# A change to a kernel

A Trainium2 kernel in raw Bass. Each change is traced through the code before it is run; then its result is given, and at the end why.

## The inputs

From the reference program:

~~~python
kernel_name = 'mk_seq_postln_d1_jaxref_r4_9d5e8f'
~~~

The reference program's inputs, by name, type and shape:

~~~text
L0_attn_hidden_states: float32 [1, 2048, 512]
L0_attn_Wq: float32 [512, 2048]
L0_attn_bq: float32 [2048]
L0_attn_Wcmp: float32 [512, 1]
L0_attn_bcmp: float32 [1]
L0_attn_Wk: float32 [512, 128]
L0_attn_bk: float32 [128]
L0_attn_Wv: float32 [512, 128]
L0_attn_bv: float32 [128]
L0_attn_Wlk: float32 [512, 2048]
L0_attn_blk: float32 [2048]
L0_attn_Wlv: float32 [512, 2048]
L0_attn_blv: float32 [2048]
L0_attn_qn_w: float32 [128]
L0_attn_kn_w: float32 [128]
L0_attn_Wo: float32 [2048, 512]
L0_attn_bo: float32 [512]
L0_ffn_gate_w: float32 [16, 512]
L0_ffn_expert_bias: float32 [16]
L0_ffn_w1: float32 [16, 512, 352]
L0_ffn_w2: float32 [16, 352, 512]
L0_ffn_w3: float32 [16, 512, 352]
L0_ffn_sw1: float32 [512, 704]
L0_ffn_sw2: float32 [704, 512]
L0_ffn_sw3: float32 [512, 704]
~~~

## The kernel

This version passes the check below. Parts that the changes do not touch are left out, as marked.

~~~python
from contextlib import ExitStack
import numpy as np
import concourse.bass as bass
from concourse import mybir
F32 = mybir.dt.float32
F32R = mybir.dt.float32r
BF16 = mybir.dt.bfloat16
I32 = mybir.dt.int32
U32 = mybir.dt.uint32
ALU = mybir.AluOpType
ACT = mybir.ActivationFunctionType
AX = mybir.AxisListType
P = 128
S = 2048
HID = 512
KC = HID // P
NH = 16
D = 128
NT = S // P
RATIO = 4
C = S // RATIO
CB = C // P
EPT = P // RATIO
TOPK = 8
ROT = D // 4
CH = 512
NCH = S // CH
TPC = CH // P
EPS = 1e-6
LN_EPS = 1e-5
NEG = -1e30
FLOOR = -1e29
TAKEN = 3e38
INTER = 352
HB = 3
E = 16
NSH = 2
EG = 4
G = E // EG
PICK = 4
PICK_G = 2
MAXT = PICK * NT + E + 2
EARLY = NCH - 1
RING = 4
QUARTERS = 4
# ... lines 46 to 54 stand in the diff
    if isinstance(count, int) and count <= 0:
        return
    eng.wait_ge(sem, count)
def build(nc, t):
    ctx = ExitStack()
    with ctx:
        def sb(name, shape, dt=F32, stack=ctx):
            return stack.enter_context(nc.sbuf_tensor(name, shape, dt))
        def sem(name, stack=ctx):
            return stack.enter_context(nc.semaphore(name))
        bank = [ctx.enter_context(nc.psum_tensor(f"bank{i}", [P, CH], F32)) for i in range(8)]
        rows = sb("acc", [P, NT, ROW])
        acc = rows[:, :, 0:HID]
        ident = sb("ident", [P, P])
        xs = nc.dram_tensor("slots_in", [MAXT * P, ROW], F32, kind="Internal").ap()
        ys = nc.dram_tensor("slots_out", [MAXT * P, HID], F32, kind="Internal").ap()
        zero_sem = sem("slots_zeroed")
        zero_count = 16 * (MAXT // 2 + (MAXT - PICK * NT) // 2)
        norm1 = (sb("ln1_mv", [P, NT, 2]), sb("ln1_rstd", [P, NT]), sb("ln1_bias", [P, NT]), sb("ln1_stats", [P, 4, 6]))
        att = ExitStack()
        with att:
            attention(nc, t, bank, acc, ident, norm1, (xs, ys), zero_sem, zero_count,
                      lambda n, s, d=F32: sb(n, s, d, att), lambda n: sem(n, att), sb)
        feed_forward(nc, t, bank, rows, ident, xs, ys, [(zero_sem, zero_count)],
                     sb, sem)
def attention(nc, t, bank, acc, ident, norm1, slots_dram, zero_sem, zero_count, sb, sem, sb_for):
    xhi = sb("xT_hi", [P, KC, S], F32R)
    xlo = sb("xT_lo", [P, KC, S], F32R)
    rope = sb("rope_tables", [P, NT, 3 * P])
    qk_hi = sb("qk_hi", [P, 4 + CB, P], F32R)
    qk_lo = sb("qk_lo", [P, 4 + CB, P], F32R)
    ck_hi, ck_lo = (w[:, 4:4 + CB, :].rearrange("p b d -> p (b d)") for w in (qk_hi, qk_lo))
    cv = sb("cv", [P, CB, D])
    band = sb("band", [P, 3 * P])
    diag = sb("diag", [P, EPT])
    bqk = sb("bqk", [P, 2, 2 * D])
    blv = sb("blv", [P, 2])
    bo = sb("bo", [P, HID])
    wraw = sb("wraw", [P, 3, KC, D])
    whi = [sb("whi0", [P, KC, 3 * D], F32R)]
    wlo = [sb("wlo0", [P, KC, 3 * D], F32R)]
    bias_rows = nc.dram_tensor("bias_rows", [NH, 2 * D], F32, kind="Internal").ap()
# ... lines 97 to 101 left out
    with s1:
        compress(nc, t, bank, xhi, xlo, acc, ident, rope, band, diag, ck_hi, ck_lo, cv, bqk, blv, bo, wraw, whi, wlo,
                 bias_rows, (w_in, b_in, blv_in, w_high, w_low, bo_in), lambda n, s, d=F32: sb_for(n, s, d, s1),
                 lambda n: once.append(nc.alloc_semaphore(name=n)) or once[-1])
    heads(nc, t, bank, xhi, xlo, acc, ident, norm1, slots_dram, zero_sem, zero_count, rope, band, diag, qk_hi, qk_lo, cv,
# ... lines 107 to 109 left out
def compress(nc, t, bank, xhi, xlo, acc, ident, rope, band, diag, ck_hi, ck_lo, cv, bqk, blv, bo, wraw, whi, wlo,
# ... lines 111 to 155 left out
    with nc.Block() as block:
        @block.sync
        def _(sp):
            for c in range(NCH):
                sp.dma_start(acc[:, c * TPC:(c + 1) * TPC, :],
# ... lines 161 to 219 left out
        def _(pe):
            def turn(c):
                pe.wait_ge(x_in[c], 16)
                for k in range(KC):
# ... lines 224 to 227 left out
                    for i in range(TPC):
                        mm = pe.transpose(bank[4 + k][:, i * P:(i + 1) * P], acc[:, c * TPC + i, k * P:(k + 1) * P],
# ... lines 230 to 253 left out
            for b in range(CB):
# ... lines 255 to 257 left out
                for j in range(TPC):
                    n = b * TPC + j
                    mm = pe.matmul(bank[b][:, :], spread[:, n, :], acc[:, n, :], start=(j == 0), stop=(j == TPC - 1))
# ... lines 261 to 315 left out
        def _(dve):
            dve.memset(ones[:, :], 1.0)
            dve.wait_ge(cmp_in, 48)
            for n in range(NT):
# ... lines 320 to 322 left out
                dve.scalar_tensor_tensor(product[:, n % 2, :], acc[:, n, :], 1.0, wcmp[:, :], ALU.mult, ALU.mult,
                                         accum_out=logit[:, n:n + 1]).then_inc(logits, 1)
            dve.wait_ge(logits, NT)
            dve.tensor_scalar(logit[:, :], logit[:, :], bcmp[:, 0:1], None, ALU.add).then_inc(wstep, 1)
# ... lines 327 to 334 left out
            dve.tensor_reduce(gsum[:, :], w4, AX.X, ALU.add).then_inc(wstep, 1)
# ... lines 336 to 345 left out
            def x_lows(c):
                for k in range(KC):
                    dve.wait_ge(x_high, c * KC + k + 1)
                    part = slice(c * CH, (c + 1) * CH)
                    dve.tensor_tensor(xlo[:, k, part], bank[4 + k][:, :], xhi[:, k, part].bitcast(F32),
                                      ALU.subtract).then_inc(x_low, 1)
            x_lows(0)
            for c in range(NCH):
# ... lines 354 to 357 left out
                part = rope[:, c * TPC:(c + 1) * TPC, :]
                weights = nw[:, :, 0:2 * ROT].unsqueeze(1).to_broadcast([P, TPC, 2, 2 * ROT])
                dve.tensor_tensor(part[:, :, 0:2 * P].rearrange("p n (g d) -> p n g d", g=2)[:, :, :, 0:2 * ROT],
                                  turned_tile[:, :, 0:1, :].to_broadcast([P, TPC, 2, 2 * ROT]), weights, ALU.mult)
                dve.tensor_tensor(part[:, :, 2 * P:3 * P].rearrange("p n (g d) -> p n g d", g=2),
# ... lines 363 to 373 left out
            dve.scalar_tensor_tensor(turned[0:ROT, :], b_kproj[ROT:2 * ROT, :], bk[ROT:2 * ROT, 0:1],
                                     sin_end[ROT:2 * ROT, :], ALU.add, ALU.mult)
            dve.scalar_tensor_tensor(turned[ROT:2 * ROT, :], b_kproj[0:ROT, :], bk[0:ROT, 0:1],
                                     sin_end[0:ROT, :], ALU.add, ALU.mult).then_inc(consts, 1)
            dve.scalar_tensor_tensor(ckT[:, :], b_kproj[:, :], bk[:, 0:1], cos_end[:, :],
                                     ALU.add, ALU.mult).then_inc(consts, 1)
            dve.wait_ge(consts, 3)
            dve.tensor_tensor(ckT[0:2 * ROT, :], ckT[0:2 * ROT, :], turned[:, :], ALU.add).then_inc(consts, 1)
            dve.wait_ge(kssq, 1)
            dve.tensor_scalar(ms[:, :], b_kssq[:, 0:CB], 1.0 / D, EPS, ALU.mult, ALU.add).then_inc(kms, 1)
            x_lows(3)
            dve.wait_ge(vproj, 1)
            dve.tensor_tensor(cv[:, :, :], b_vproj[:, :].rearrange("p (b d) -> p b d", b=CB),
                              bv[:, :].unsqueeze(1).to_broadcast([P, CB, D]), ALU.add)
# ... lines 388 to 394 left out
def heads(nc, t, bank, xhi, xlo, acc, ident, norm1, slots_dram, zero_sem, zero_count, rope, band, diag, qk_hi, qk_lo, cv,
# ... lines 396 to 429 left out
    xs, ys = slots_dram
# ... lines 431 to 450 left out
    class At:
        def __init__(self, i, j, first, last):
            self.live = not (first and j < 0) and not (last and j >= STEPS)
# ... lines 454 to 462 left out
    def steps(i, first=False, last=False):
        for j in range(-2 if first else 0, STEPS + (8 if last else 0)):
            yield lambda off, j=j: At(i, j + off, first, last)
# ... lines 466 to 472 left out
    def compressed(a):
        at = 2 * P if in_one(a.tile) else 0
        return b_score[a.two][:, at:at + width(a.tile)]
    def local(a):
        return (b_score[a.two] if in_one(a.tile) else b_local)[:, local_cols(a.tile)]
    def pe_scores(pe, a):
        n, tile, w = a.n, a.tile, width(a.tile)
        q = (qk_hi[:, a.two, :], qk_lo[:, a.two, :])
        def keys(first, count):
            return tuple(x[:, :, :].rearrange("p s d -> p (s d)")[:, first * P:first * P + count] for x in (qk_hi, qk_lo))
# ... lines 483 to 485 left out
        if in_one(tile):
            first = 2 if tile else 3
            dst = b_score[a.two][:, (first - 2) * P:2 * P + w]
            three_products(pe, dst, q, keys(first, (4 - first) * P + w), True, True).then_inc(s_sc, 1)
# ... lines 490 to 517 left out
    def pe_context(pe, a):
# ... lines 519 to 525 left out
        for m, (val, pt) in enumerate(parts):
# ... lines 527 to 535 left out
    def pe_pair(pe, i, **ends):
        for at in steps(i, **ends):
            for off, stage in ((0, pe_scores), (-2, pe_turn), (2, pe_qkv), (1, pe_qkT), (-2, pe_context), (-3, pe_out)):
                if at(off).live:
                    stage(pe, at(off))
    def dve_acc(dve, a):
# ... lines 542 to 544 left out
        dve.tensor_tensor(acc[:, a.tile, :], acc[:, a.tile, :], b_out[:, :], ALU.add).then_inc(s_acc, 1)
    def dve_ctx(dve, a):
        dve.wait_ge(s_ctxh, a.n + 1)
        dve.scalar_tensor_tensor(clo[:, a.two, :], b_ctx[:, 0:P], blv[:, a.par:a.par + 1], chi[:, a.two, :].bitcast(F32),
                                 ALU.add, ALU.subtract).then_inc(s_ctxl, 1)
    def dve_select(dve, a):
# ... lines 551 to 557 left out
        dve.tensor_tensor(ending, ending, diag[:, :], ALU.add).then_inc(s_top, 1)
# ... lines 559 to 561 left out
        dve.tensor_tensor_reduce(pl[:, lc], local(a), mask, 1.0, NEG, ALU.add, ALU.max,
# ... lines 563 to 574 left out
    def dve_nat(dve, a):
# ... lines 576 to 578 left out
        dve.tensor_tensor(nat[:, a.two, :, 0:P], b_qkv[:, 0:2 * D].rearrange("p (g d) -> p g d", g=2),
                          bqk[:, a.par, :].rearrange("p (g d) -> p g d", g=2), ALU.add).then_inc(s_nat, 1)
# ... lines 581 to 600 left out
    def dve_pair(dve, i, **ends):
        for at in steps(i, **ends):
            for off, stage in ((-4, dve_acc), (-3, dve_ctx), (0, dve_select), (2, dve_nat),
                               (1, dve_qk_low), (0, dve_keep)):
                if at(off).live:
                    stage(dve, at(off))
            a = at(0)
            if a.live and at(NT).live and a.tile == WO_AT + 1:
                dve_wo(dve, a.head + 1, 1 - a.par)
            for off, stage in ((-7, dve_ln_bias), (-6, dve_ln_eps), (-5, dve_ln_mean), (-4, dve_ln_stats)):
                if at(off).final:
                    stage(dve, at(off))
    def dve_ln_stats(dve, a):
        dve.wait_ge(s_acc, a.n + 1)
        dve.bn_stats(ln_stats[:, a.tile % 4, :], acc[:, a.tile, :]).then_inc(s_lnst, 1)
# ... lines 616 to 618 left out
    def dve_ln_eps(dve, a):
        dve.wait_ge(s_lnmv, a.tile + 1)
        dve.tensor_scalar(ln_rstd[:, a.tile:a.tile + 1], ln_mv[:, a.tile, 1:2], LN_EPS, None, ALU.add).then_inc(s_lneps, 1)
# ... lines 622 to 625 left out
    def act_ln(act, a):
        act.wait_ge(s_lnb, a.tile + 1)
        act.activation(acc[:, a.tile, :], acc[:, a.tile, :], ACT.Identity, bias=ln_bias[:, a.tile:a.tile + 1],
# ... lines 629 to 680 left out
    def act_pair(act, i, **ends):
        for at in steps(i, **ends):
            for off, stage in ((-3, act_ctx), (-2, act_probT), (1, act_scale_keys), (0, act_exp), (1, act_qkT), (2, act_v), (2, act_squares)):
                if at(off).live:
                    stage(act, at(off))
            a = at(0)
            if a.live and at(NT).live:
# ... lines 688 to 691 left out
            if at(-7).final:
                act_ln(act, at(-7))
# ... lines 694 to 700 left out
    def pool_rope(pool, a):
# ... lines 702 to 710 left out
        part = roped[:, a.two, :, 0:2 * ROT].rearrange("p g (s d) -> p g s d", s=2)
        swapped = cross[:, :, :].rearrange("p g (s d) -> p g s d", s=2)[:, :, ::-1, :]
        pool.tensor_tensor(part, part, swapped, ALU.add).then_inc(s_rope, 1)
# ... lines 714 to 716 left out
    def pool_bo(pool, tile):
        if tile == 0:
            pool.wait_ge(bo_in, 16)
        pool.tensor_tensor(acc[:, tile, :], acc[:, tile, :], bo[:, :], ALU.add).then_inc(s_bo, 1)
# ... lines 721 to 724 left out
    def pool_pair(pool, i, **ends):
        for at in steps(i, **ends):
            for off, stage in ((-1, pool_prob), (2, pool_rope), (2, pool_rstd)):
                if at(off).live:
                    stage(pool, at(off))
            a = at(0)
            if a.live and isinstance(a.head, int) and a.head == 0:
                pool_bo(pool, a.tile)
            if a.live and at(NT).live and a.tile - 1 in W_AT:
                pool_weights(pool, a.head + 1, 1 - a.par, W_AT.index(a.tile - 1))
            if at(-6).final:
                pool_ln_rstd(pool, at(-6))
    NP = NH // 2
    with nc.Block() as block:
        @block.sync
        def _(sp):
# ... lines 741 to 753 left out
            def zero(n, dst, parts):
                part = dst.shape[1] // parts
                sp.dma_start(dst[n * 2 * P:(n + 1) * 2 * P, :].rearrange("(p a) (b d) -> p (a b) d", a=2, b=parts),
                             zeros[:, 0:part].unsqueeze(1).to_broadcast([P, 2 * parts, part])).then_inc(zero_sem, 16)
# ... lines 758 to 769 left out
            for n in range(PICK * NT // 2, MAXT // 2):
                zero(n, ys, 4)
# ... lines 772 to 778 left out
        def _(pe):
            for i in range(NP):
                pe_pair(pe, i, first=i == 0, last=i == NP - 1)
        @block.vector
        def _(dve):
            dve_wo(dve, 0, 0)
            for i in range(NP):
                dve_pair(dve, i, first=i == 0, last=i == NP - 1)
        @block.scalar
        def _(act):
            act_wo(act, 0, 0)
            act.wait_ge(s_const, 2)
            for i in range(NP):
                act_pair(act, i, first=i == 0, last=i == NP - 1)
        @block.gpsimd
        def _(pool):
# ... lines 795 to 799 left out
            for i in range(NP):
                pool_pair(pool, i, first=i == 0, last=i == NP - 1)
def feed_forward(nc, t, bank, rows, ident, xs, ys, zeroed, sb_in, sem_in):
    whole = ExitStack()
    def sb(name, shape, dt=F32, stack=whole):
        return sb_in(name, shape, dt, stack)
    def sem(name, stack=whole):
        return sem_in(name, stack)
    with whole:
        slots = sb("slots", [P, NT, PICK], U32)
# ... lines 810 to 821 left out
        s_pick = [sem(f"picks_added{j}") for j in range(2)]
        acc = rows[:, :, 0:HID]
        front(nc, t, bank, rows, ident, xs, zeroed, slots, tile_expert, first_tile, neghalf, x, x_in,
              ring_hi, ring_lo, staged, s_piece, sb, sem)
        routed(nc, t, bank, acc, ident, xs, ys, slots, tile_expert, first_tile, x, x_in, ring_hi, ring_lo, staged,
               s_piece, s_pick, sb, sem)
        combine(nc, t, bank, acc, ident, ys, slots, mv, rstd, neghalf, stats, ring_hi, ring_lo, s_pick, sb, sem)
def quarter(q):
    return slice(q * WCOLS // QUARTERS, (q + 1) * WCOLS // QUARTERS)
def three_products(pe, out, hi_lo_w, hi_lo_x, first, last):
    (wh_, wl_), (xh_, xl_) = hi_lo_w, hi_lo_x
    pe.matmul(out, wl_, xh_, start=first, stop=False)
    pe.matmul(out, wh_, xl_, start=False, stop=False)
    return pe.matmul(out, wh_, xh_, start=False, stop=last)
def w13_cols(w, k):
    at = (w * KC + k) * INTER
    return at, at + INTER
def w2_cols(b):
    at = 2 * KC * INTER + b * HID
    return at, at + HID
def gather_add(pool, acc, ys, slots, s_pick, b):
    if b >= 2:
        pool.wait_ge(s_pick[b % 2], 16 * TPC * (b // 2))
    k, c = BATCHES[b]
    for n in range(c * TPC, (c + 1) * TPC):
        pool.indirect_dma_start(acc[:, n, :], None, ys[:, :],
                                bass.IndirectOffsetOnAxis(ap=slots[:, n, k:k + 1], axis=0),
                                bounds_check=MAXT * P - 1, oob_is_err=False,
                                compute_op=ALU.add).then_inc(s_pick[b % 2], 16)
def front(nc, t, bank, rows, ident, xs, zeroed, slots, tile_expert, first_tile, neghalf, x, x_in,
          whi, wlo, staged, s_piece, sb, sem):
    acc = rows[:, :, 0:HID]
# ... lines 854 to 859 left out
    st = ExitStack()
    with st:
# ... lines 862 to 888 left out
        g_in, w_in, s_turned, s_raw, s_gl, s_lgc, s_gb, s_sig, s_r, s_pick, s_count, s_slots = (sem(n, st) for n in (
# ... lines 890 to 892 left out
        s_xt, s_xhi, s_xlo, s_u1, s_u3, s_silu, s_u3c, s_hhi, s_dn, s_y, s_yadd = (sem(n, st) for n in (
# ... lines 894 to 898 left out
        b_logits, b_u1, b_u3, b_y = bank[1], bank[2], bank[3], bank[4:8]
        b_count, b_load = bank[0][:, 0:NT * E], bank[0][:, NT * E:NT * E + E]
        def x_bank(c, k):
            return b_y[k] if c == 0 else bank[k % 2]
# ... lines 903 to 934 left out
        with nc.Block() as block:
            @block.sync
            def _(sp):
# ... lines 938 to 951 left out
                for c in range(NCH):
                    sp.wait_ge(s_scat[c], 16 * TPC * PICK)
                sp.dma_start(x[:, :], xs[P:2 * P, :]).then_inc(x_in, 16)
            @block.tensor
            def _(pe):
                def gate_turn(i):
                    c, k = divmod(i, KC)
                    wait_for(pe, s_raw, i - KC + 1)
                    for j in range(TPC):
                        mm = pe.transpose(b_y[k][:, j * P:(j + 1) * P], acc[:, c * TPC + j, k * P:(k + 1) * P], ident[:, :])
# ... lines 962 to 975 left out
                def turn(c, k):
# ... lines 977 to 982 left out
                    for i in range(TPC):
                        mm = pe.transpose(x_bank(c, k)[:, i * P:(i + 1) * P], acc[:, c * TPC + i, k * P:(k + 1) * P],
                                          ident[:, :])
                    mm.then_inc(s_xt, 1)
                def up(c, q):
# ... lines 988 to 998 left out
                    for w, dst, done in ((0, b_u1, s_u1), (1, b_u3, s_u3)):
                        if w:
                            wait_hid(pe, m - 1)
                        for k in range(KC):
                            at = w13_cols(w, k)[0] + b * P
                            mm = three_products(pe, dst[0:rows, :],
                                                (whi[:, seq_slot(s), at:at + rows], wlo[:, seq_slot(s), at:at + rows]),
                                                (xhi[:, k, :], xlo[:, k, :]), k == 0, k == KC - 1)
                        mm.then_inc(done, 1)
                def down(c, q):
# ... lines 1009 to 1013 left out
                    for i in range(TPC):
# ... lines 1015 to 1017 left out
                        mm = three_products(pe, b_y[i][:, :], (hhi[0:rows, m % 2, cols], hlo[0:rows, m % 2, cols]),
                                            (whi[0:rows, seq_slot(s), lo_:hi_], wlo[0:rows, seq_slot(s), lo_:hi_]),
                                            q == 0, q == NB - 1)
                        if q == NB - 1:
                            mm.then_inc(s_y, 1)
                    if q < NB - 1:
                        mm.then_inc(s_dn, 1)
                def counts():
                    pe.wait_ge(s_pick, 1)
# ... lines 1027 to 1047 left out
                for c in range(EARLY):
                    up(c, 0)
                    for q in range(1, NB):
                        up(c, q)
                        more = q == NB - 1 and c + 1 < EARLY
# ... lines 1053 to 1063 left out
            def _(act):
                def gate_raw(i):
                    act.wait_ge(s_turned, i + 1)
                    wait_for(act, s_gl, i - RAWS + 1)
                    act.copy(raw[:, i % RAWS, :], b_y[i % KC][:, :]).then_inc(s_raw, 1)
# ... lines 1069 to 1076 left out
                done = 0
                for i in range(NCH * KC):
                    gate_raw(i)
                    if i >= 7 and i % 2:
                        piece_high(done)
                        done += 1
# ... lines 1083 to 1087 left out
                while done < 2 * QUARTERS:
                    piece_high(done)
                    done += 1
                for c in range(EARLY):
                    for q in range(NB):
# ... lines 1093 to 1100 left out
                        more = q == NB - 1 and c + 1 < EARLY
# ... lines 1102 to 1105 left out
                        if q == 1:
                            wait_for(act, s_y, c * TPC)
# ... lines 1108 to 1113 left out
                        for _ in range(2):
                            if done < PIECES:
                                piece_high(done)
                                done += 1
            @block.gpsimd
            def _(pool):
# ... lines 1120 to 1136 left out
                for n in range(NT):
                    for k in range(PICK):
                        pool.indirect_dma_start(xs[:, :], bass.IndirectOffsetOnAxis(ap=slots[:, n, k:k + 1], axis=0),
                                                rows[:, n, :], None, bounds_check=MAXT * P - 1,
                                                oob_is_err=False).then_inc(s_scat[n // TPC], 16)
                    if n % 2:
                        pool.wait_ge(s_scat[n // TPC], 16 * PICK * (n % TPC + 1))
                for c in range(NCH):
                    pool.wait_ge(s_scat[c], 16 * TPC * PICK)
            @block.vector
            def _(dve):
# ... lines 1148 to 1152 left out
                def running(x, bufs, view):
                    shift = 1
                    while shift < E:
                        y = bufs[0]
                        then(dve.tensor_tensor(view(y, 0), view(x, 0), view(x, shift), ALU.add))
# ... lines 1158 to 1180 left out
                then(dve.tensor_tensor(choice[:, :, :], sig[:, :, :], ebias[:, :].unsqueeze(1).to_broadcast([P, NT, E]),
                                       ALU.add))
# ... lines 1183 to 1185 left out
                for o in range(G):
                    other = gbest[:, :, o:o + 1]
                    if o + 1 < G:
                        then(dve.tensor_tensor(cmp[:, :, o + 1:G], other.to_broadcast([P, NT, G - o - 1]),
                                               gbest[:, :, o + 1:G], ALU.is_ge))
                        then(dve.tensor_tensor(grank[:, :, o + 1:G], grank[:, :, o + 1:G], cmp[:, :, o + 1:G], ALU.add))
                    if o:
                        then(dve.tensor_tensor(cmp[:, :, 0:o], other.to_broadcast([P, NT, o]), gbest[:, :, 0:o], ALU.is_gt))
                        then(dve.tensor_tensor(grank[:, :, 0:o], grank[:, :, 0:o], cmp[:, :, 0:o], ALU.add))
# ... lines 1195 to 1198 left out
                then(dve.tensor_scalar(grank[:, :, :], grank[:, :, :], -1.0, -NEG, ALU.add, ALU.mult))
                then(dve.tensor_tensor(c4, c4, gm, ALU.add))
# ... lines 1201 to 1204 left out
                limit = best[:, :, PICK - 1:PICK].to_broadcast([P, NT, E])
# ... lines 1206 to 1208 left out
                then(dve.tensor_reduce(csum[:, :], cmp[:, :, :], AX.X, ALU.add))
                then(dve.tensor_scalar(csum[:, :], csum[:, :], -1.0, float(PICK), ALU.mult, ALU.add))
# ... lines 1211 to 1214 left out
                then(dve.tensor_tensor(by_tile(ties, 0), cmp[:, :, :], choice[:, :, :], ALU.add))
                picked = by_tile(ties, 0)
                dve.tensor_copy(pickedb[:, :, :], picked).then_inc(s_pick, 1)
                then(dve.tensor_tensor(sig[:, :, :], sig[:, :, :], picked, ALU.mult))
                then(dve.tensor_reduce(csum[:, :], sig[:, :, :], AX.X, ALU.add))
# ... lines 1220 to 1227 left out
                then(dve.tensor_reduce(load[:, :], by16[:, :, :], AX.X, ALU.add))
# ... lines 1229 to 1231 left out
                then(dve.scalar_tensor_tensor(upto[:, :], total, 1.0, load[:, :], ALU.add, ALU.subtract))
                then(dve.tensor_scalar(load[:, :], upto[:, :], float(P), None, ALU.mult))
                then(dve.tensor_tensor(slotf[:, :, :], within, load[:, :].unsqueeze(1).to_broadcast([P, NT, E]), ALU.add))
                dve.nop().then_inc(s_count, 1)
                halves = (choice, cmp)
                for k in range(PICK):
                    then(dve.scalar_tensor_tensor(halves[k % 2][:, :, :], place, float(k + 1), slotf[:, :, :],
                                                  ALU.is_equal, ALU.mult))
                    then(dve.tensor_reduce(slot4[:, :, k:k + 1], halves[k % 2][:, :, :], AX.X, ALU.add))
                dve.tensor_copy(slots[:, :, :], slot4[:, :, :]).then_inc(s_slots, 1)
                def first_tiles():
                    then(dve.tensor_scalar(load[:, :], total, 1.0, None, ALU.add))
                    then(dve.tensor_copy(first_tile[:, E:E + 1], load[:, E - 1:E]))
                    then(dve.tensor_copy(first_tile[:, 0:E], upto[:, :]))
                    then(dve.tensor_tensor(byt[:, :, :], ramp[:, :].unsqueeze(2).to_broadcast([P, MAXT, E]),
                                           upto[:, :].unsqueeze(1).to_broadcast([P, MAXT, E]), ALU.is_ge))
                    then(dve.tensor_reduce(texp[:, :], byt[:, :, :], AX.X, ALU.add))
                    then(dve.tensor_scalar(texp[:, :], texp[:, :], -1.0, 0.0, ALU.add, ALU.max))
                    then(dve.tensor_copy(tile_expert[:, :], texp[:, :]))
                def add_shared(c):
                    dve.wait_ge(s_scat[c], 16 * TPC * PICK)
                    for i in range(TPC):
                        n = c * TPC + i
                        dve.wait_ge(s_y, n + 1)
                        dve.tensor_tensor(acc[:, n, :], acc[:, n, :], b_y[i][:, :], ALU.add).then_inc(s_yadd, 1)
                for m in range(POOL_BLOCKS, EARLY * NB):
                    c, q = divmod(m, NB)
                    more = q == NB - 1 and c + 1 < EARLY
                    hidden(dve, m)
                    if more:
                        x_low(c + 1, 0)
                        x_low(c + 1, 1)
                    hidden_low(dve, m)
                    if more:
                        x_low(c + 1, 2)
                        x_low(c + 1, 3)
                    if c and q == 0:
                        add_shared(c - 1)
                    if c == 1 and q == 3:
                        first_tiles()
                add_shared(EARLY - 1)
def routed(nc, t, bank, acc, ident, xs, ys, slots, tile_expert, first_tile, x, x_in, whi, wlo, staged, s_piece, s_pick,
           sb, sem):
    st = ExitStack()
    with st:
        xhi = sb("xshi", [P, KC, P], F32R, st)
        xlo = sb("xslo", [P, KC, P], F32R, st)
        gate = sb("sgate", [P, INTER], F32, st)
        hid = sb("shid", [P, INTER], F32, st)
# ... lines 1281 to 1287 stand in the diff
        s_share = sem("slot_share_copied", st)
        s_hi, s_w, s_xt, s_u1, s_u3, s_ht, s_dn, s_xhi, s_silu, s_hhi, s_y, s_xlo, s_h, s_hlo = (
            sem(n, st) for n in ("w_high", "w_ready", "m_xt", "m_up1", "m_up3", "m_ht", "m_down",
                                 "m_xhi", "m_silu", "m_hhi", "m_y", "m_xlo", "m_h", "m_hlo"))
        b_xt, b_ht, b_u1, b_u3, b_dn = bank[0], bank[1], bank[2], bank[3], bank[4]
        LAST = E + NSH - 1
        def first_of(eng, e):
            return eng.value_load(first_tile[0:1, e:e + 1], min_val=e + 1, max_val=MAXT - 2)
        def staged_in(eng, f, q):
            if f == 1:
                eng.wait_ge(s_piece[q], 16 * 4)
            else:
                eng.wait_ge(st_in[q], 16 * (f - 1))
        def flat(w):
            return w[:, :, :].rearrange("p s c -> p (s c)")
        with nc.Block() as block:
            @block.sync
            def _(sp):
                for f in range(2, LAST + 1):
                    for q in range(QUARTERS):
                        sp.wait_ge(s_w, (f - 1) * QUARTERS + q + 1)
                        sp.dma_start(staged[:, quarter(q)], t["wexp"][f, :, quarter(q)]).then_inc(st_in[q], 16)
            @block.gpsimd
            def _(pool):
                pool.memset(spare[:, :], 0.0).then_inc(s_w, QUARTERS)
                for f in range(1, LAST + 1):
                    if f >= RING:
                        free_at = first_of(pool, f - RING + 1)
                        pool.wait_ge(s_dn, free_at)
                        pool.tensor_tensor(spare[:, 0:1], spare[:, 1:2], spare[:, 1:2], ALU.add)
                    for q in range(QUARTERS):
                        done = (f - 1) * QUARTERS + q + 1
                        staged_in(pool, f, q)
                        pool.tensor_copy(whi[:, f % RING, quarter(q)], staged[:, quarter(q)]).then_inc(s_hi, 1)
# ... lines 1322 to 1327 stand in the diff
            @block.tensor
            def _(pe):
                def turn(g):
                    pe.wait_ge(x_in, g * 16)
                    if not isinstance(g, int):
                        pe.wait_ge(s_xlo, g - 1)
                    for k in range(KC):
                        mm = pe.transpose(b_xt[:, k * P:(k + 1) * P], x[:, k * P:(k + 1) * P], ident[:, :])
                    mm.then_inc(s_xt, 1)
                def up(g, w, slot):
                    if w == 0:
                        pe.wait_ge(s_xlo, g)
                    else:
                        pe.wait_ge(s_h, g)
                    dst = (b_u1, b_u3)[w][:, 0:INTER]
                    for k in range(KC):
                        lo_, hi_ = w13_cols(w, k)
                        mm = three_products(pe, dst, (xhi[:, k, :], xlo[:, k, :]),
                                            (whi[:, slot, lo_:hi_], wlo[:, slot, lo_:hi_]), k == 0, k == KC - 1)
                    mm.then_inc((s_u1, s_u3)[w], 1)
                def turn_hidden(g):
                    pe.wait_ge(s_h, g)
                    for b in range(HB):
                        rows = hb_rows(b)
                        mm = pe.transpose(b_ht[0:rows, b * P:(b + 1) * P], hid[:, b * P:b * P + rows], ident[:, :])
                    mm.then_inc(s_ht, 1)
                def down(g):
                    e = pe.value_load(tile_expert[0:1, bass.ds(g - 1, 1)], min_val=0, max_val=E - 1)
                    at = pe.snap((e % RING) * WCOLS)
                    pe.wait_ge(s_hlo, g)
                    for b in range(HB):
                        rows = hb_rows(b)
                        cols = bass.ds(at + w2_cols(b)[0], HID)
                        mm = three_products(pe, b_dn[:, :], (hhi[0:rows, b, :], hlo[0:rows, b, :]),
                                            (flat(whi)[0:rows, cols], flat(wlo)[0:rows, cols]), b == 0, b == HB - 1)
                    mm.then_inc(s_dn, 1)
                turn(1)
                for e in range(E):
                    pe.wait_ge(s_w, (e + 1) * QUARTERS)
                    with pe.Fori(first_of(pe, e), first_of(pe, e + 1)) as g:
                        up(g, 0, e % RING)
                        turn_hidden(g)
# ... lines 1370 to 1372 left out
                end = first_of(pe, E)
# ... lines 1374 to 1376 left out
            def _(act):
# ... lines 1378 to 1389 left out
                def y_store(g):
                    r = act.snap((g - 1) * P)
                    act.wait_ge(s_dn, g)
                    act.wait_ge(y_out, g * 16)
                    act.copy(y[:, :], b_dn[:, :]).then_inc(s_y, 1)
                    act.wait_ge(s_y, g)
                    act.dma_start(ys[bass.ds(r, P), :], y[:, :]).then_inc(y_out, 16)
                x_high(1)
                load(2)
                end = first_of(act, E)
# ... lines 1400 to 1409 left out
            def _(dve):
# ... lines 1411 to 1414 left out
                def h_low(g):
# ... lines 1416 to 1419 left out
                    dve.tensor_tensor(hlo[0:rows, 2, :], b_ht[0:rows, 2 * P:3 * P],
                                      hhi[0:rows, 2, :].bitcast(F32), ALU.subtract).then_inc(s_hlo, 1)
                def slot_share(g):
                    dve.wait_ge(s_h, g)
                    dve.wait_ge(x_in, g * 16)
                    e = dve.value_load(tile_expert[0:1, bass.ds(g, 1)], min_val=0, max_val=E - 1)
                    col = dve.snap(e + HID)
                    dve.tensor_copy(share[:, :], x[:, bass.ds(col, 1)]).then_inc(s_share, 1)
                dve.memset(hid[:, :], 0.0).then_inc(s_h, 1)
                dve.memset(y[:, :], 0.0).then_inc(y_out, 16)
                slot_share(1)
                x_low(1)
                end = first_of(dve, E)
                with dve.Fori(1, end) as g:
                    h_low(g)
                    dve.wait_ge(s_silu, g)
                    dve.wait_ge(s_u3, g)
                    dve.wait_ge(s_share, g)
                    dve.scalar_tensor_tensor(hid[:, :], gate[:, :], share[:, 0:1], b_u3[:, 0:INTER],
                                             ALU.mult, ALU.mult).then_inc(s_h, 1)
                    slot_share(g + 1)
                    x_low(g + 1)
                h_low(end)
def combine(nc, t, bank, acc, ident, ys, slots, mv, rstd, neghalf, stats, whi, wlo, s_pick, sb, sem):
    st = ExitStack()
    with st:
        NB = NSH * HB
        LATE = EARLY * TPC
        spare_hi = whi[:, 2, :]
        xhi, xlo = (spare_hi[:, j * KC * CH:(j + 1) * KC * CH].rearrange("p (k c) -> p k c", k=KC) for j in range(2))
        hhi, hlo = (wlo[:, j, 0:NB * CH].rearrange("p (b c) -> p b c", b=NB) for j in (2, 3))
        gate = [sb(f"late_gate{i}", [P, CH], F32, st) for i in range(2)]
        hid = [sb("late_hid", [P, CH], F32, st)] * 2
        s_st, s_mv, s_eps, s_pow, s_done, s_store = (sem(x, st) for x in (
            "ln2_stats", "ln2_mv", "ln2_eps", "ln2_pow", "ln2_done", "ln2_store"))
        s_xt, s_xhi, s_xlo, s_up, s_silu, s_hid, s_hhi, s_hlo, s_y, s_late = (sem(x, st) for x in (
            "late_xt", "late_xhi", "late_xlo", "late_up", "late_silu", "late_hid", "late_hhi", "late_hlo", "late_y",
            "late_added"))
        s_bias = sem("ln2_bias", st)
        b_y = (bank[6], bank[7], bank[0], bank[1])
        def slot(s):
            return (E + s) % RING
        def added(eng, c):
            b = BATCHES.index((PICK - 1, c))
# ... lines 1464 to 1470 stand in the diff
                for k in range(KC):
                    wait_for(pe, s_xlo, k - 1)
                    for i in range(TPC):
                        mm = pe.transpose(bank[k % 2][:, i * P:(i + 1) * P], acc[:, LATE + i, k * P:(k + 1) * P],
                                          ident[:, :])
                    mm.then_inc(s_xt, 1)
                pe.wait_ge(s_xlo, KC)
                for q in range(NB):
                    s, b = divmod(q, HB)
                    rows = hb_rows(b)
                    wait_for(pe, s_hid, q - 1)
                    for w in range(2):
                        for k in range(KC):
                            at = w13_cols(w, k)[0] + b * P
                            mm = three_products(pe, bank[2 + 2 * w + q % 2][0:rows, :],
                                                (whi[:, slot(s), at:at + rows], wlo[:, slot(s), at:at + rows]),
                                                (xhi[:, k, :], xlo[:, k, :]), k == 0, k == KC - 1)
                    mm.then_inc(s_up, 1)
                for i in range(TPC):
                    cols = slice(i * P, (i + 1) * P)
                    for q in range(NB):
                        if i == 0:
                            pe.wait_ge(s_hlo, q + 1)
                        s, b = divmod(q, HB)
                        rows = hb_rows(b)
                        lo_, hi_ = w2_cols(b)
                        mm = three_products(pe, b_y[i][:, :], (hhi[0:rows, q, cols], hlo[0:rows, q, cols]),
                                            (whi[0:rows, slot(s), lo_:hi_], wlo[0:rows, slot(s), lo_:hi_]),
                                            q == 0, q == NB - 1)
                    mm.then_inc(s_y, 1)
            @block.scalar
            def _(act):
                for k in range(KC):
                    act.wait_ge(s_xt, k + 1)
                    act.copy(xhi[:, k, :], bank[k % 2][:, :]).then_inc(s_xhi, 1)
                def silu(q):
                    rows = hb_rows(q % HB)
                    act.wait_ge(s_up, q + 1)
# ... lines 1509 to 1515 stand in the diff
                for q in range(NB):
                    rows = hb_rows(q % HB)
                    act.wait_ge(s_hid, q + 1)
# ... lines 1519 to 1532 stand in the diff
                                       ALU.pow).then_inc(s_pow, 1)
# ... lines 1534 to 1564 stand in the diff
                    dve.tensor_tensor(hlo[0:rows, q, :], hid[q % 2][0:rows, :], hhi[0:rows, q, :].bitcast(F32),
                                      ALU.subtract).then_inc(s_hlo, 1)
                for k in range(KC):
                    dve.wait_ge(s_xhi, k + 1)
                    dve.tensor_tensor(xlo[:, k, :], bank[k % 2][:, :], xhi[:, k, :].bitcast(F32),
# ... lines 1570 to 1596 stand in the diff
    import concourse.bacc as bacc
    from concourse.bass_utils import run_bass_kernel_spmd as run
    a = {n.replace("L0_attn_", "").replace("L0_ffn_", "f_"): np.ascontiguousarray(x) for n, x in inputs.items()}
    x = a["hidden_states"][0]
    def by_head(w):
        return w.reshape(KC, P, NH, D).transpose(2, 1, 0, 3).reshape(NH, P, KC * D)
    wh = np.concatenate([
        by_head(a["Wq"]), by_head(a["Wlk"]), by_head(a["Wlv"]),
        a["bq"].reshape(NH, D, 1), a["blk"].reshape(NH, D, 1),
        np.broadcast_to(a["blv"].reshape(NH, 1, D), (NH, P, D)),
    ], axis=2)
    w1 = np.concatenate([a["f_w1"], a["f_sw1"].reshape(HID, NSH, INTER).transpose(1, 0, 2)])
    w3 = np.concatenate([a["f_w3"], a["f_sw3"].reshape(HID, NSH, INTER).transpose(1, 0, 2)])
    w2 = np.concatenate([a["f_w2"], a["f_sw2"].reshape(NSH, INTER, HID)])
    ne = E + NSH
    w2 = np.concatenate([w2, np.zeros((ne, HB * P - INTER, HID), np.float32)], axis=1)
    w13 = np.stack([w1, w3], axis=1).reshape(ne, 2, KC, P, INTER).transpose(0, 3, 1, 2, 4).reshape(ne, P, -1)
    wexp = np.concatenate([w13, w2.reshape(ne, HB, P, HID).transpose(0, 2, 1, 3).reshape(ne, P, -1)], axis=2)
    inv = np.float32(1.0) / np.float32(10000.0) ** (np.arange(ROT, dtype=np.float32) * np.float32(2.0 / (2 * ROT)))
    ang = np.arange(S, dtype=np.float32)[None, :] * inv.astype(np.float32)[:, None]
    cos, sin = np.cos(ang).astype(np.float32), np.sin(ang).astype(np.float32)
    cos_t = np.concatenate([cos, cos, np.ones((P - 2 * ROT, S), np.float32)])
    sin_t = np.concatenate([sin, -sin, sin, -sin])
    q, k = np.arange(P)[:, None], np.arange(2 * P)[None, :]
    sel = np.stack([(k[:, :P] == j * EPT + q // RATIO).astype(np.float32) for j in range(TPC)], axis=1)
    rel = q + P - k
    band = np.where((rel >= 0) & (rel <= P), 0.0, NEG).astype(np.float32)
    diag = np.where(np.arange(EPT)[None, :] * RATIO + RATIO - 1 <= q, 0.0, NEG).astype(np.float32)
    arrays = {
        "x": x, "sel": sel, "Wcmp": a["Wcmp"].reshape(1, HID), "bcmp": a["bcmp"].reshape(1, 1), "Wk": a["Wk"], "Wv": a["Wv"],
        "norm_w": np.stack([a["kn_w"], a["qn_w"], np.concatenate([a["kn_w"][:2 * ROT], a["qn_w"][:2 * ROT]])], axis=1), "bk": a["bk"].reshape(D, 1), "bv": a["bv"].reshape(1, D),
        "bo": a["bo"].reshape(1, HID), "wh": wh, "Wo": a["Wo"], "gateT": a["f_gate_w"].T,
        "ebias": a["f_expert_bias"].reshape(1, E), "wexp": wexp,
        "tri": np.stack([np.triu(np.ones((P, P), np.float32), 1), np.ones((P, P), np.float32)], axis=1),
        "ramp": np.arange(MAXT, dtype=np.float32).reshape(1, MAXT),
        "ident": np.eye(P, dtype=np.float32), "cos": cos_t, "sin": sin_t, "band": band, "diag": diag,
    }
    arrays = {n: np.ascontiguousarray(v) for n, v in arrays.items()}
    nc = bacc.Bacc("TRN2", target_bir_lowering=False, num_devices=1)
    t = {n: nc.dram_tensor(f"in_{n}", v.shape, F32, kind="ExternalInput").ap() for n, v in arrays.items()}
    out = nc.dram_tensor("out", [1, S, HID], F32, kind="ExternalOutput").ap()
# ... lines 1638 to 1641 left out
~~~

## The check

Each version is built for the chip and then run in the instruction-level simulator with its race detector on. The run must end, and the outputs must be finite and agree with the reference within bounds. A version can fail by a data race, a semaphore race, a deadlock, NaN or inf, wrong values, a read of memory that it has not written, or a refusal by the build. The simulator fills memory that was never written with NaN and refuses most reads of bytes that still belong to an earlier tile. The race detector takes semaphore waits and drains, with what follows from them, as order. Queue order serves between TensorE's matmuls and transposes, except in the row-tile case below; on another engine it does not order a compute instruction's write after an earlier compute instruction's read, whatever the distance. It also counts as data races, when nothing orders them, two engines on one PSUM bank and 32-partition quadrant, reads included; two matmuls from different row tiles of one tiling mode into one bank and quadrant; and two Pool instructions in which different Q7 cores both read or both write the same 16 partitions, the cores being counted from each operand's start partition. A wait on an engine's compute instruction covers its earlier compute instructions. Most reads of SBUF or PSUM bytes last written under another tensor's name are refused, padding included.

## Change 1, to the kernel above

~~~diff
--- before.py
+++ after.py
@@ -46,9 +46,9 @@
 WCOLS = 2 * KC * INTER + HB * HID
 HEAD_COLS = 3 * KC * D + 2 + D
 ROW = HID + E
-BATCHES = ([(k, c) for k in range(3) for c in range(EARLY)]
-           + [(3, 0), (0, 3), (3, 1), (1, 3), (3, 2), (2, 3), (3, 3)])
-AHEAD = 0
+BATCHES = ([(0, c) for c in range(EARLY)]
+           + [(1, 0), (1, 1), (1, 2), (0, 3), (2, 0), (2, 1), (1, 3), (2, 2), (3, 0), (2, 3), (3, 1), (3, 3), (3, 2)])
+AHEAD = EARLY
 def hb_rows(b):
     return min(P, INTER - b * P)
 def wait_for(eng, sem, count):
@@ -1281,7 +1281,7 @@
         hhi = sb("shhi", [P, HB, P], F32R, st)
         hlo = sb("shlo", [P, HB, P], F32R, st)
         y = sb("yslot", [P, HID], F32, st)
-        spare = sb("spare", [P, 4], F32, st)
+        spare = sb("spare", [P, 5], F32, st)
         share = sb("slot_share", [P, 1], F32, st)
         st_in = [sem(f"staged_in{q}", st) for q in range(QUARTERS)]
         y_out = sem("yslot_out", st)
@@ -1322,6 +1322,13 @@
                         pool.wait_ge(s_hi, done)
                         pool.tensor_tensor(wlo[:, f % RING, quarter(q)], staged[:, quarter(q)],
                                            whi[:, f % RING, quarter(q)].bitcast(F32), ALU.subtract).then_inc(s_w, 1)
+                def stored_through(e):
+                    pool.wait_ge(y_out, first_of(pool, e + 1) * 16 + 16)
+                    at = E - e
+                    pool.tensor_tensor(spare[:, at:at + 1], spare[:, 1:2], spare[:, 1:2], ALU.add)
+                stored_through(E - PICK)
+                for b in range(AHEAD):
+                    gather_add(pool, acc, ys, slots, s_pick, b)
                 end = first_of(pool, E)
                 pool.wait_ge(y_out, end * 16 + 16)
                 pool.wait_ge(x_in, end * 16 + 16)
@@ -1464,7 +1471,7 @@
             eng.wait_ge(s_pick[b % 2], 16 * TPC * (b // 2 + 1))
         def norms(n):
             return slice(n, n + TPC) if n < LATE else slice(n, n + 1)
-        STARTS = [*range(0, LATE, TPC), *range(LATE, NT)]
+        ORDER = [0, TPC, *range(LATE, NT), 2 * TPC]
         with nc.Block() as block:
             @block.tensor
             def _(pe):
@@ -1509,7 +1516,7 @@
                     act.activation(gate[q % 2][0:rows, :], bank[2 + q % 2][0:rows, :], ACT.Silu).then_inc(s_silu, 1)
                 def normed(j):
                     act.wait_ge(s_bias, j + 1)
-                    for n in range(*norms(STARTS[j]).indices(NT)):
+                    for n in range(*norms(ORDER[j]).indices(NT)):
                         act.activation(acc[:, n, :], acc[:, n, :], ACT.Identity, bias=mv[:, n, 1:2],
                                        scale=rstd[:, n:n + 1]).then_inc(s_done, 1)
                 silu(0)
@@ -1519,14 +1526,12 @@
                     act.copy(hhi[0:rows, q, :], hid[q % 2][0:rows, :]).then_inc(s_hhi, 1)
                     if q + 1 < NB:
                         silu(q + 1)
-                    if q >= 4:
-                        normed(q - 4)
-                for j in range(2, len(STARTS)):
+                for j in range(len(ORDER)):
                     normed(j)
             @block.gpsimd
             def _(pool):
                 def power(j):
-                    part = norms(STARTS[j])
+                    part = norms(ORDER[j])
                     size = len(range(*part.indices(NT)))
                     pool.wait_ge(s_eps, j + 1)
                     pool.tensor_tensor(rstd[:, part], rstd[:, part], neghalf[:, 0:1].to_broadcast([P, size]),
@@ -1534,31 +1539,30 @@
                 pool.wait_ge(s_xhi, KC)
                 pool.wait_ge(s_xlo, KC)
                 for b in range(AHEAD, len(BATCHES)):
-                    if b == len(BATCHES) - 1:
-                        pool.wait_ge(s_pick[(b - 1) % 2], 16 * TPC * ((b - 1) // 2 + 1))
                     gather_add(pool, acc, ys, slots, s_pick, b)
-                    if b == len(BATCHES) - 3:
-                        power(0)
-                for j in range(1, len(STARTS)):
+                for j in range(len(ORDER)):
                     power(j)
             @block.vector
             def _(dve):
+                done = [0]
                 def moments(n):
+                    done[0] += 1
                     dve.bn_stats(stats[:, n % 2, :], acc[:, n, :]).then_inc(s_st, 1)
-                    dve.wait_ge(s_st, n + 1)
+                    dve.wait_ge(s_st, done[0])
                     dve.bn_aggr(mv[:, n, :], stats[:, n % 2, :]).then_inc(s_mv, 1)
                 def shifted(j):
-                    part = norms(STARTS[j])
-                    dve.wait_ge(s_mv, part.stop)
+                    part = norms(ORDER[j])
+                    dve.wait_ge(s_mv, done[0])
                     dve.tensor_scalar(rstd[:, part], mv[:, part, 1], LN_EPS, None, ALU.add).then_inc(s_eps, 1)
                 def less_mean(j):
-                    part = norms(STARTS[j])
+                    part = norms(ORDER[j])
                     dve.wait_ge(s_pow, j + 1)
                     dve.scalar_tensor_tensor(mv[:, part, 1], mv[:, part, 0], -1.0, rstd[:, part],
                                              ALU.mult, ALU.mult).then_inc(s_bias, 1)
                 def late_block(q):
                     rows = hb_rows(q % HB)
                     dve.wait_ge(s_silu, q + 1)
+                    wait_for(dve, s_hlo, q)
                     dve.tensor_tensor(hid[q % 2][0:rows, :], gate[q % 2][0:rows, :], bank[4 + q % 2][0:rows, :],
                                       ALU.mult).then_inc(s_hid, 1)
                     dve.wait_ge(s_hhi, q + 1)
@@ -1570,27 +1574,25 @@
                                       ALU.subtract).then_inc(s_xlo, 1)
                 for q in range(NB):
                     late_block(q)
-                    if q % 2 == 0:
-                        added(dve, q // 2)
-                    moments(2 * q)
-                    moments(2 * q + 1)
-                    if q % 2:
-                        shifted(q // 2)
-                    if q >= 3 and q % 2:
-                        less_mean(q // 2 - 1)
-                added(dve, EARLY)
-                for n in range(LATE, NT):
-                    dve.wait_ge(s_y, n - LATE + 1)
-                    dve.tensor_tensor(acc[:, n, :], acc[:, n, :], b_y[n - LATE][:, :], ALU.add).then_inc(s_late, 1)
-                    dve.wait_ge(s_late, n - LATE + 1)
-                    moments(n)
-                    shifted(n - LATE + EARLY)
-                    less_mean(n - LATE + EARLY - 1)
-                less_mean(len(STARTS) - 1)
+                for j, first in enumerate(ORDER):
+                    part = norms(first)
+                    if first <= LATE:
+                        added(dve, first // TPC)
+                    for n in range(*part.indices(NT)):
+                        if n >= LATE:
+                            dve.wait_ge(s_y, n - LATE + 1)
+                            dve.tensor_tensor(acc[:, n, :], acc[:, n, :], b_y[n - LATE][:, :], ALU.add).then_inc(s_late, 1)
+                            dve.wait_ge(s_late, n - LATE + 1)
+                        moments(n)
+                    shifted(j)
+                    if j:
+                        less_mean(j - 1)
+                less_mean(len(ORDER) - 1)
             @block.sync
             def _(sp):
-                for n in range(NT):
-                    sp.wait_ge(s_done, n + 1)
+                order = [n for first in ORDER for n in range(*norms(first).indices(NT))]
+                for i, n in enumerate(order):
+                    sp.wait_ge(s_done, i + 1)
                     sp.dma_start(t["out"][n * P:(n + 1) * P, :], acc[:, n, :]).then_inc(s_store, 16)
                 sp.wait_ge(s_store, 16 * NT)
 def kernel(**inputs):
~~~

### Trace

1. The hunks in order.
 - Constants: `BATCHES` is reordered to 16 entries and `AHEAD` goes from 0 to `EARLY` = 3.
 - `routed` allocation: `spare` widens from 4 to 5 columns.
 - `routed`, Pool: adds `stored_through(E - PICK)` (waits on `y_out`, writes a `spare` column) and `gather_add` for b = 0, 1, 2, touching `acc`, `ys`, `slots`, `s_pick`.
 - `combine`: `STARTS` becomes `ORDER = [0, 4, 12, 13, 14, 15, 8]`.
 - `combine`, ACT: the `normed` calls all move behind the hidden loop.
 - `combine`, Pool: the extra wait before the last batch and the early `power(0)` go.
 - `combine`, DVE: `moments` counts with `done[0]`, `shifted` waits on that count, `late_block` gains `wait_for(dve, s_hlo, q)`, and all norms follow the late blocks.
 - `combine`, SP: stores follow `ORDER`.

2. Batch positions by chunk: c0 at b = 0, 3, 7, 11; c1 at 1, 4, 8, 13; c2 at 2, 5, 10, 15; c3 at 6, 9, 12, 14. Each (k, c) with k in 0..3 appears once. Could two accumulating gathers of one chunk be in flight together? `pool.wait_ge(s_pick[b % 2], 16 * TPC * (b // 2))` before batch b needs all of its parity up to b-2; the wait at b-1 covered b-3. The smallest distance is 2, at c3, 12 to 14: batch 14 waits for 64*7 = 448 on `s_pick[0]`, which batches 0, 2, ..., 12 (seven) give. The removed wait for b-1 served (2,3) followed directly by (3,3) in the old list; now batch 15 is (3,2) and its predecessor is batch 10. Covered.

3. Can a count on `s_pick` be met by a mixture? At most one batch per parity is in flight, since the next of that parity waits for the full total. `added` gives c0: b = 11, 64*6 = 384 on `s_pick[1]`; c1: b = 13, 448; c3: b = 14, 512 on `s_pick[0]`; c2: b = 15, 512 on `s_pick[1]`. Each is a full-batch total. The DMA page of the Trainium skill warns that two DMAs sharing a semaphore make partial counts ambiguous; these waits are for the sum of everything issued on that semaphore up to the batch waited for, and Pool issues the next batch of that parity only after its own wait for that full total, so they are sound.

4. Early gathers: are the rows of pick 0 in `ys` when read? `place` is compared with `float(k + 1)`. Its definition is left out; `upto` is built as `total + 1 - load`, so `total` is a prefix over experts, and the position of a pick in the same kind of running count makes k = 0 the lowest of four distinct experts. That is at most expert 12 = `E - PICK`. `stored_through(12)` waits for `first_tile[13] * 16 + 16`.

5. Is that count one short? `dve.memset(y...)` gives `y_out` 16. `y_store(g)` waits for g*16, stores at rows (g-1)*P, and leaves (g+1)*16. `down(g)` uses `tile_expert[g - 1]`, so `y_store(g)` stores tile g-1. The last tile of expert 12 is first(13)-1, stored by `y_store(first(13))`, after which `y_out` is first(13)*16+16. Exactly the wait. Example: first(13) = 30 gives 496, reached when tile 29 has landed. Stores are serial through the `g * 16` wait, so no mixture meets it.

6. Do ACT's later stores to `ys` conflict with these gathers? They write tiles of experts 13 and up, and pick 0 rows lie in tiles below first(13). Addresses differ. Would a detector take the whole `ys` operand? In `front` eight scatters into `xs[:, :]` run between two waits (n = 0 and 1, four each); a whole-tensor reading would make those colliding writes, and that code passes, which points to element addresses.

7. `acc` in the early gathers: tiles 0..11. The DVE `add_shared` writes and the scatter reads of `rows` are in the previous block, and nothing printed in `routed` touches `acc`. `slots` is written in `front` too. PE in `combine` transposes tiles 12..15 only, and the first c3 gather is b = 6, behind `wait_ge(s_xhi, KC)` and `wait_ge(s_xlo, KC)`. b = 3 and b = 4 wait for batches 1 and 2, and `s_pick` belongs to the outer scope.

8. Deadlock in `routed`: Pool reaches the new wait after loading all weights through f = 17, whose own slot wait is `s_dn` at first(14). Tiles of expert 12 need nothing further from Pool. Closed.

9. `spare`: `at` = 16-12 = 4, inside 5 columns. `spare[:, 1:2]` was written by the full memset under the same name. Pool's waits on `s_hi` lie behind later Pool copies, and a wait on an instruction covers earlier ones, so the memset is ordered. The operand is SBUF, legal for Pool; growth is 4 bytes per partition.

10. `late_block`: `hid` is one buffer twice. Block q writes it after block q-1 read it for `hlo` on DVE and for `hhi` on ACT. The interleaved `moments` waits are gone; does anything replace their ordering? `wait_for(dve, s_hlo, q)` covers the DVE read: q = 0 returns, q = 1 waits 1, q = 5 waits 5. The ACT read is covered by `dve.wait_ge(s_hhi, q)` of the previous block. `gate` is rewritten by `silu(q + 1)` after ACT waited `s_hid` at q+1. PE banks keep their `s_hid` wait.

11. `moments`: sequence 0..7, 12..15, 8..11. The slot n%2 alternates at the joins too (7 to 12, 15 to 8). `bn_stats` overwrites a slot read two calls ago; the `s_st` wait of the call between is on a `bn_stats` issued after that `bn_aggr`, so it covers the read. Counts: first 1, tile 12 gives 9, last (tile 11) gives 16.

12. `shifted`/`power`/`less_mean`/`normed`: j runs 0..6. `shifted(0)` waits `s_mv` 4, `shifted(1)` 8, `shifted(2)` 9, `shifted(5)` 12, `shifted(6)` 16. `less_mean(j)` overwrites `mv[..., 1]` after `s_pow` j+1, which follows `s_eps` j+1, hence the DVE read in `shifted(j)`. Pool starts `power(0)` after issuing all batches; these need no norm from DVE. DVE waits for power(0) only after shifted(1). No cycle.

13. Late tiles: `added(dve, 3)` is reached because `12 <= LATE`; 13..15 skip it. `s_late` waits 1..4, the `s_y` wait protects `b_y`. For 8, `added(dve, 2)` waits batch 15. ACT increments `s_done` in `ORDER`, and SP's flattened list has 16 tiles in that same order: i = 8 is tile 12, i = 15 is tile 11. `s_store` ends at 256.

14. No fault is found. The riskiest new access is the early gather from `ys` while ACT still stores later experts; `pool.wait_ge(y_out, first_of(pool, e + 1) * 16 + 16)` closes it, with the unseen definition of `place` and the detector's address precision as the residual risk. The forecast is a pass.

Verdict before the run: it passes the check (chance of passing: 84 in 100).

### Result

The version passed the check.

## Why change 1 passed

A near version was refused by the build:

~~~text
IndexError: slice (Some(4), Some(5), None) for dimension 1 is out of range [0, 4] for [128, 4]
  line 826, in feed_forward: routed(nc, t, bank, acc, ident, xs, ys, slots, tile_expert, first_tile, x, x_in, ring_hi, ring_lo, staged,
  line 1310, in routed: @block.gpsimd
  line 1329, in _: stored_through(E - PICK)
  line 1328, in stored_through: pool.tensor_tensor(spare[:, at:at + 1], spare[:, 1:2], spare[:, 1:2], ALU.add)
~~~

From that version to this one:

~~~diff
--- before.py
+++ after.py
@@ -1282,5 +1282,5 @@
         hlo = sb("shlo", [P, HB, P], F32R, st)
         y = sb("yslot", [P, HID], F32, st)
-        spare = sb("spare", [P, 4], F32, st)
+        spare = sb("spare", [P, 5], F32, st)
         share = sb("slot_share", [P, 1], F32, st)
         st_in = [sem(f"staged_in{q}", st) for q in range(QUARTERS)]
@@ -1563,4 +1563,5 @@
                     rows = hb_rows(q % HB)
                     dve.wait_ge(s_silu, q + 1)
+                    wait_for(dve, s_hlo, q)
                     dve.tensor_tensor(hid[q % 2][0:rows, :], gate[q % 2][0:rows, :], bank[4 + q % 2][0:rows, :],
                                       ALU.mult).then_inc(s_hid, 1)
~~~

`stored_through(E - PICK)` computes `at = E - e` = 16 - 12 = 4 and writes `spare[:, 4:5]`. With `spare` at `[P, 4]` that slice is out of range. The near run stopped there in the builder with `IndexError: slice (Some(4), Some(5), None) ... out of range [0, 4]`. `spare = sb("spare", [P, 5], F32, st)` makes it legal, and the full memset of `spare` supplies column 1, which the add reads.

The other differing line is `wait_for(dve, s_hlo, q)`. `hid` is one buffer listed twice, so block q overwrites what DVE read for `hlo` in block q-1. The stated checker rule is that DVE queue order does not order a write after an earlier read. Before the change, `moments` between blocks waited on `s_st`, which covered that read. The change moves `moments` away, so the `s_hlo` wait replaces it. Its removal alone was not run, because the near build stopped first.

The early gathers hold by count. `y_store(g)` leaves `y_out` at (g+1)*16, and Pool waits for `first_of(pool, 13) * 16 + 16`, so tiles of experts up to 12 have landed. This needs pick 0 to be the lowest of four distinct experts. The lines that define `place` are left out, but the passing run agrees with it.

On a chip. No chip run of this version is shown, and a pass in the simulator leaves that open.

The trace in hindsight. The forecast was right. Step 9 settled the point on which the near version fell: `at` = 4 inside five columns. Step 10 closed the other differing line, with waits of 1 to 5 for blocks 1 to 5. Recounted: the sixteen positions, 384, 448, 512 and 512 for `added`, `s_dn` at first(14), the `s_mv` waits and the 16 stores. Step 4 rested on the left-out definition of `place`, and step 6 inferred from passing code how the detector treats indirect addresses. The pass is consistent with both, for these inputs only.

To carry over. When a helper is called with a new argument, compute the column it indexes against the declared width. When work is moved out of a loop over a reused buffer, list the waits that leave with it and find what now orders each overwrite after the earlier read.
